# A change to a kernel

A Trainium2 kernel in raw Bass. Each change is traced through the code before it is run; then its result is given, and at the end why.

## The inputs

The reference program's inputs, by name, type and shape:

~~~text
L0_attn_x: float32 [16, 512, 128]
L0_attn_W_in: float32 [128, 512]
L0_attn_b_in: float32 [512]
L0_attn_conv_w: float32 [256, 1, 4]
L0_attn_conv_b: float32 [256]
L0_attn_W_x: float32 [256, 32]
L0_attn_b_x: float32 [32]
L0_attn_W_dt: float32 [256, 256]
L0_attn_b_dt: float32 [256]
L0_attn_A_log: float32 [256, 16]
L0_attn_D: float32 [256]
L0_attn_W_out: float32 [256, 128]
L0_attn_b_out: float32 [128]
L0_ffn_router_w: float32 [8, 128]
L0_ffn_w1: float32 [8, 128, 512]
L0_ffn_b1: float32 [8, 512]
L0_ffn_w2: float32 [8, 512, 128]
L0_ffn_b2: float32 [8, 128]
L1_attn_w_kv: float32 [128, 256]
L1_attn_w_q: float32 [64, 128]
L1_attn_b_q: float32 [64]
L1_attn_w_out: float32 [128, 128]
L1_attn_b_out: float32 [128]
L1_ffn_w_gate: int32 [384, 128]
L1_ffn_w_up: int32 [384, 128]
L1_ffn_w_down: int32 [128, 384]
~~~

## The kernel

This version passes the check below. Parts that the changes do not touch are left out, as marked.

~~~python
import concourse.bass as bass
from concourse import mybir
from contextlib import ExitStack
class Steps:
    def __init__(self, sem, names):
        self.sem, self.names, self.per = sem, list(names), len(names)
    def upto(self, group, name):
        return group * self.per + self.names.index(name) + 1
class Group:
    def __init__(self, off, reg=None, stride=2):
        self.off, self.reg, self.stride, self.par = off, reg, stride, off % 2
    def __add__(self, k):
        return Group(self.off + k, self.reg, self.stride)
    def __sub__(self, k):
        return self + -k
    def __mul__(self, k):
        return k * self.off if self.reg is None else self.reg * (self.stride * k) + k * self.off
    __rmul__ = __mul__
    def __floordiv__(self, k):
        return Group(self.off // k, self.reg, self.stride // k)
    def least(self, k):
        return self.off >= k
def prog(nc, P):
# ... lines 24 to 27 left out
    ALU = mybir.AluOpType
    ACT = mybir.ActivationFunctionType
    AX = mybir.AxisListType
    x = P["L0_attn_x"]
    B, L, D = x.shape
    DI = P["L0_attn_W_dt"].shape[0]
    NH = DI // 128
    N = 16
    TOK = B * L
    TILES = TOK // 128
    E, FF = P["L0_ffn_b1"].shape
    CAP = -(-3 * TOK // (2 * E))
    SLOTS = E * CAP
    EPS = 1e-5
    SEQ = 2
    G = B // SEQ
    GT = SEQ * L
    KT = GT // 128
    TAPS = 4
    PAD = TAPS - 1
    HG = P["w_gateT"].shape[1]
    KH, KF = HG // 128, FF // 128
    HEADS = 16
    QD = D // 2
    QH, DV = QD // HEADS, D // HEADS
    SL = B // 2 + 1
    C8 = 8
    TB = L // 128
    BQ = 4
    ctx = ExitStack()
    with ctx:
        here = [ctx]
        def sb(n, s, d=fp32):
            return here[0].enter_context(nc.sbuf_tensor(n, s, d))
        def pb(n, s, d=fp32):
            return here[0].enter_context(nc.psum_tensor(n, s, d))
        def sem(n):
            return ctx.enter_context(nc.semaphore(n))
        slots_in = nc.dram_tensor("slots_in", (SLOTS, D), fp32, kind="Internal").ap()
        slots_out = nc.dram_tensor("slots_out", (SLOTS, D), fp32, kind="Internal").ap()
# ... lines 68 to 74 left out
        NA, NB = 8, 4
# ... lines 76 to 93 left out
        A = sb("A", [128, NH * N])
# ... lines 95 to 180 left out
        rsA = sb("rsA", [128, B])
# ... lines 182 to 223 left out
        NRM_DVE = Steps(sem("nrm_dve"), ["stats", "aggr", "center"])
        NRM_POOL = Steps(sem("nrm_pool"), ["rstd", "nmr"])
        NRM_ACT = Steps(sem("nrm_act"), ["norm", "t0", "t1"])
        NRM_PE = Steps(sem("nrm_pe"), ["t0", "t1"])
        PRE_DVE = Steps(sem("pre_dve"), [f"conv{h}_{k}" for h in range(NH) for k in range(TAPS - 1)] +
                        ["delta0", "delta1", "w0", "w1"])
        PRE_POOL = Steps(sem("pre_pool"), ["part2", "cut2", "part3", "cast3"])
        PRE_ACT = Steps(sem("pre_act"), ["xh0", "xh1", "xh2", "xh3", "u0", "u1", "z0", "z1", "z2", "z3", "b0", "b1", "cut1",
                                         "dt0", "dt1", "spexp0", "dt2", "dt3", "spexp1", "spln0", "spln1"])
        PRE_PE = Steps(sem("pre_pe"), ["xh0", "xh1", "xh2", "xh3", "z0", "z1", "z2", "z3", "b0", "b1",
                                       "dt0", "dt1", "dt2", "dt3"])
        Z_ACT = Steps(sem("z_act"), ["silu"])
        POST_DVE = Steps(sem("post_dve"), ["yt0", "yt1", "yz0", "yz1", "res0", "res1", "stats", "aggr", "center",
                                           "mx", "lm", "sm", "pr", "eq", "ms", "oh", "oc", "rank",
                                           "base", "kept", "lost", "srow", "sidx", "grow", "gidx", "gw"])
        POST_POOL = Steps(sem("post_pool"), ["rstd", "nmr", "carry"] + [f"pre{k}" for k in range(KT)])
        POST_ACT = Steps(sem("post_act"), ["norm", "t0", "t1", "ex"])
        POST_PE = Steps(sem("post_pe"), ["out0", "out1", "t0", "t1", "logits", "cum"])
        m_exp, m_mul, m_scan, m_bc, m_sum = (sem(n) for n in ("m_exp", "m_mul", "m_scan", "m_bc", "m_sum"))
        NS = NH * N
        UE = CAP // 512
        UNITS = E * UE
        s_we = [sem(f"s_we{i}") for i in range(2)]
        s_xe = [sem(f"s_xe{i}") for i in range(2)]
        s_ye = [sem(f"s_ye{i}") for i in range(2)]
        e_T, e_xT, e_h, e_gelu, e_y, e_add = (sem(n) for n in ("e_T", "e_xT", "e_h", "e_gelu", "e_y", "e_add"))
        s_w3 = sem("s_w3")
        s_wk = sem("s_wk")
        s_gx = [sem(f"s_gx{i}") for i in range(B // BQ)]
        s_fin = sem("s_fin")
        A_JOBS = [f"t{i}" for i in range(4)] + [f"g{i}" for i in range(4)] + ["q0", "q1", "v0", "v1", "v2", "r0", "r1", "k0", "k1"]
        A_DVE = Steps(sem("a_dve"), [f"{n}{i}" for i in range(B // BQ) for n in ("x2_", "stats", "aggr", "center")])
        A_POOL = Steps(sem("a_pool"), [f"{n}{i}" for i in range(B // BQ) for n in ("rstd", "nmr")])
        A_ACT = Steps(sem("a_act"), [f"norm{i}" for i in range(B // BQ)] + A_JOBS)
        A_PE = Steps(sem("a_pe"), A_JOBS)
        T_DVE = Steps(sem("t_dve"), [f"qk{d}" for d in range(QH)] + ["s01", "s23", "s", "max", "sub", "den", "rden"] +
                      [f"{n}{l}" for l in range(BQ) for n in ("pv", "o")] + ["norm"])
        T_ACT = Steps(sem("t_act"), ["exp"])
        B_DVE = Steps(sem("b_dve"), ["x3", "stats", "aggr", "center"])
        B_POOL = Steps(sem("b_pool"), ["rstd", "nmr"])
        B_ACT = Steps(sem("b_act"), ["oT", "norm", "xT"])
        B_PE = Steps(sem("b_pe"), ["oT", "proj", "xT"])
        F_PE = Steps(sem("f_pe"), ["g0", "u0", "g1", "u1", "g2", "u2", "down"])
        F_ACT = Steps(sem("f_act"), [f"silu{k}" for k in range(KH)])
        F_DVE = Steps(sem("f_dve"), [f"h{k}" for k in range(KH)] + ["x4"])
        TU = B // BQ * TB
        def run_units(eng, unit, last):
            body = 2 * UE
            for k in range(body):
                unit(Group(k))
            with eng.Fori(0, UNITS // body - 2) as i:
                for k in range(body):
                    unit(Group(body + k, i, body))
            for k in range(UNITS - body, UNITS):
                unit(Group(k))
            last(Group(UNITS))
        A_PLACES = {1: ["", "", "t0", "t1"], 2: ["t2 t3", "g0 g1", "g2 g3", "q0 q1"], 3: ["v0 v1", "v2 r0", "r1 k0", "k1"]}
        def run_last(chunk, job, unit):
            for i in range(B // BQ):
                chunk(0, i)
            for name in A_JOBS:
                job(0, name)
            def places(t):
                nxt, c = t // BQ + 1, t % BQ
                def row_chunk(i):
                    if nxt < TB and c < 2:
                        chunk(nxt, 2 * c + i)
                def jobs(place):
                    if nxt < TB and c >= 1:
                        for name in A_PLACES[c][place].split():
                            job(nxt, name)
                return row_chunk, jobs
            for t in range(TU + 2):
                unit(t, *places(t))
        NW = P["n_weights"]
        block = ctx.enter_context(nc.Block())
        def tiles(ap):
            return ap.rearrange("b (j p) d -> p (b j) d", p=128)
        JOBS = ([("PRE", f"xh{i}", i % 2, PRE_ACT, f"xh{i}") for i in range(4)] +
# ... lines 303 to 311 left out
        AHEAD = {"POST": -1, "PRE": 1, "NRM": 2, "Z": 0}
        JOB_AT = {(j[0], j[1]): i for i, j in enumerate(JOBS)}
        def bank(stage, name):
            return pJ[JOBS[JOB_AT[stage, name]][2]][:, :]
        def after(eng, period, stage, name):
            at = JOB_AT[stage, name]
            back = [(period, j) for j in JOBS[:at][::-1]] + [(period - 1, j) for j in JOBS[::-1]] + [(period - 2, j) for j in JOBS[::-1]] + [(period - 3, j) for j in JOBS[::-1]]
            for p, j in back:
                q = p + AHEAD[j[0]]
                exists = q.off >= 0 and (p.reg is not None or q.off < G)
                if j[2] == JOBS[at][2] and exists:
                    eng.wait_ge(j[3].sem, j[3].upto(q, j[4]))
                    return
        def settle(eng):
            eng.sem_inc(s_passed, 1)
        def run_groups(eng, main, stages):
            def period(g):
                for n in range(N):
                    if main and (g.reg is not None or 0 <= g.off < G):
                        main(g, n)
                    for stage, aux in stages:
                        q = g + AHEAD[stage]
                        if q.off >= 0 and (q.reg is not None or q.off < G):
                            aux(q, n)
# ... lines 336 to 343 left out
        def _(sp):
            sp.dma_start(xres[:, 0:KT, :], tiles(x)[:, 0:KT, :]).then_inc(s_x, 16)
            sp.dma_start(cols[:, :], P["cols"]).then_inc(s_w, 16)
            sp.dma_start(w_in[:, :], P["L0_attn_W_in"]).then_inc(s_w, 16)
            sp.dma_start(w_dt[:, :, :], P["L0_attn_W_dt"].rearrange("(k p) n -> p k n", p=128)).then_inc(s_w, 16)
            for c in range(3):
                sp.dma_start(w_b[:, :, 32 * c:32 * c + N],
                             P["L0_attn_W_x"][:, N:2 * N].rearrange("(k p) n -> p k n", p=128)).then_inc(s_w, 16)
                sp.dma_start(w_b[:, :, 32 * c + N:32 * c + 2 * N],
                             P["L0_attn_W_x"][:, N:2 * N].rearrange("(k p) n -> p k n", p=128)).then_inc(s_w, 16)
            sp.dma_start(w_out[:, :, :], P["L0_attn_W_out"].rearrange("(k p) n -> p k n", p=128)).then_inc(s_w, 16)
            sp.dma_start(b_out[:, :], P["L0_attn_b_out"].rearrange("(a n) -> a n", a=1)).then_inc(s_w, 16)
            sp.dma_start(rt_w[:, :], P["router_wT"]).then_inc(s_w, 16)
            with sp.Fori(1, G) as g:
                sp.wait_ge(s_x, 16 * g)
                sp.dma_start(xres[:, bass.ds(g * KT, KT), :], tiles(x)[:, bass.ds(g * KT, KT), :]).then_inc(s_x, 16)
            sp.wait_ge(s_zr, 1)
            for k in range(8):
                sp.dma_start(slots_in[k * (SLOTS // 8):(k + 1) * (SLOTS // 8), :].rearrange("(p r) d -> p (r d)", p=128),
                             zero).then_inc(s_zero, 16)
            sp.wait_ge(POST_DVE.sem, POST_DVE.upto(G - 1, "gw"))
            sp.wait_ge(s_scat, 16 * TILES)
            def weights(e):
                par = e.par
                if e.least(2):
                    sp.wait_ge(e_add, (e - 1) * UE)
                one = lambda n: P[n][bass.ds(e * 1, 1)]
                sp.dma_start(w1[par][:, :], one("L0_ffn_w1").rearrange("a d f -> d (a f)")).then_inc(s_we[par], 16)
                sp.dma_start(w2[par][:, :, :], one("L0_ffn_w2").rearrange("a (k p) d -> p (a k) d", p=128)).then_inc(s_we[par], 16)
                sp.dma_start(b1[par][:, :], one("b1T").rearrange("a p k -> p (a k)")).then_inc(s_we[par], 16)
                sp.dma_start(b2[par][:, :], one("L0_ffn_b2").to_broadcast([128, D])).then_inc(s_we[par], 16)
            def load(t):
                if t.least(2):
                    sp.wait_ge(e_T, (t - 2) * 1 + 1)
                sp.dma_start(xe[t.par][:, :, :], slots_in[bass.ds(t * 512, 512), :].rearrange("(k p) d -> p k d", p=128)
                             ).then_inc(s_xe[t.par], 16)
            def unit(t):
                if t.off % UE == 0:
                    weights(t // UE)
                load(t)
            load_w3 = [(wq, "w_qT"), (bq, "bq"), (wo, "w_outT"), (bo, "bo"), (wkr, "wkr"), (mask8, "mask8"), (gi, "w_gateT"), (ui, "w_upT")]
            for dst, name in load_w3:
                sp.dma_start(dst[:, :], P[name]).then_inc(s_w3, 16)
            sp.dma_start(di[:, :, :], P["w_downT"].rearrange("(k p) d -> p k d", p=128)).then_inc(s_w3, 16)
            run_units(sp, unit, lambda t: None)
            for t in range(TU):
                j, c = t // BQ, t % BQ
                sp.wait_ge(F_DVE.sem, F_DVE.upto(t, "x4"))
                src = xres[:, :, :].rearrange("p (b j) d -> p b j d", j=TB)[:, BQ * c:BQ * c + BQ, j, :]
                sp.dma_start(P["out"][BQ * c:BQ * c + BQ, 128 * j:128 * j + 128, :].rearrange("b p d -> p b d"), src).then_inc(s_out, 16)
            sp.wait_ge(s_out, 16 * TU)
        @block.gpsimd
        def _(pool):
# ... lines 397 to 420 left out
            def nrm_aux(q, slot):
                if slot == 10:
                    pool.wait_ge(NRM_DVE.sem, NRM_DVE.upto(q, "center"))
                    pool.tensor_tensor(rstd[:, :], veps[:, :], half, ALU.pow).then_inc(NRM_POOL.sem, 1)
                    pool.wait_ge(NRM_POOL.sem, NRM_POOL.upto(q, "rstd"))
                    pool.tensor_tensor(nmr[:, :], nmean[:, :], rstd[:, :], ALU.mult).then_inc(NRM_POOL.sem, 1)
# ... lines 427 to 441 left out
            def post_aux(q, slot):
# ... lines 443 to 447 left out
                if slot == 13:
# ... lines 449 to 454 left out
                    for k in range(KT):
                        pool.wait_ge(POST_POOL.sem, POST_POOL.upto(q, f"pre{k - 1}" if k else "carry"))
                        pool.tensor_tensor(pre[:, k + 1, :], pre[:, k, :], oh[:, k, :], ALU.add).then_inc(POST_POOL.sem, 1)
                if slot == 15:
                    if not q.least(1):
                        pool.wait_ge(s_zero, 16 * 8)
                    pool.wait_ge(POST_ACT.sem, POST_ACT.upto(q, "norm"))
                    pool.wait_ge(POST_DVE.sem, POST_DVE.upto(q, "sidx"))
                    settle(pool)
# ... lines 464 to 467 left out
            run_groups(pool, None, [("POST", post_aux), ("PRE", pre_aux), ("NRM", nrm_aux)])
            def unit(t):
                if t.least(1):
                    store(t - 1)
            def store(t):
                pool.wait_ge(e_add, (t + 1) * 1)
                settle(pool)
                pool.dma_start(slots_out[bass.ds(t * 512, 512), :].rearrange("(k p) d -> p k d", p=128),
                               ye[t.par][:, :, :]).then_inc(s_ye[t.par], 16)
            run_units(pool, unit, lambda t: store(t - 1))
            pool.wait_ge(s_ye[0], 16 * (UNITS // 2))
            pool.wait_ge(s_ye[1], 16 * (UNITS // 2))
            def gather(j, i):
                if j >= 1:
                    pool.wait_ge(A_DVE.sem, A_DVE.upto(j - 1, f"x2_{i}"))
                for l in range(BQ * i, BQ * i + BQ):
                    pool.indirect_dma_start(out=gx[:, l, :], out_offset=None, in_=slots_out,
                                            in_offset=bass.IndirectOffsetOnAxis(ap=gidx[:, TB * l + j:TB * l + j + 1], axis=0),
                                            bounds_check=SLOTS - 1, oob_is_err=False).then_inc(s_gx[i], 16)
            def chunk(j, i):
                four = slice(BQ * i, BQ * i + BQ)
                if j == 0:
                    gather(0, i)
                pool.wait_ge(A_DVE.sem, A_DVE.upto(j, f"center{i}"))
                pool.tensor_tensor(rsA[:, four], veA[:, four], halfs[:, four], ALU.pow).then_inc(A_POOL.sem, 1)
                pool.wait_ge(A_POOL.sem, A_POOL.upto(j, f"rstd{i}"))
                pool.tensor_tensor(nrA[:, four], nmA[:, four], rsA[:, four], ALU.mult).then_inc(A_POOL.sem, 1)
                if j + 1 < TB:
                    gather(j + 1, i)
            def norm_b(t):
                pool.wait_ge(B_DVE.sem, B_DVE.upto(t, "center"))
                pool.tensor_tensor(rsB[:, :], veB[:, :], halfs[:, 0:BQ], ALU.pow).then_inc(B_POOL.sem, 1)
                pool.wait_ge(B_POOL.sem, B_POOL.upto(t, "rstd"))
                pool.tensor_tensor(nrB[:, :], nmB[:, :], rsB[:, :], ALU.mult).then_inc(B_POOL.sem, 1)
            def last_unit(t, row_chunk, jobs):
                if 1 <= t <= TU:
                    norm_b(t - 1)
                row_chunk(0)
                row_chunk(1)
            run_last(chunk, lambda j, name: None, last_unit)
        @block.scalar
        def _(act):
            act.wait_ge(s_w, 16 * NW)
            act.activation(A[:, :], c_alog, ACT.Exp).then_inc(s_A, 1)
            act.wait_ge(s_A, 1)
            act.mul(A[:, :], A[:, :], -1.0)
# ... lines 514 to 518 left out
            def main(g, n):
                for h in range(NH):
                    s = NH * n + h
                    if s == 0:
                        act.wait_ge(PRE_DVE.sem, PRE_DVE.upto(g, "delta1"))
                    if g.least(1) or s >= NA:
                        act.wait_ge(m_scan, g * NS + s - NA + 1)
                    act.activation(dA[s % NA][:, :, 1:L], dl[g.par][:, h, :].rearrange("p (b t) -> p b t", b=SEQ)[:, :, 1:L],
                                   ACT.Exp, scale=A[:, N * h + n:N * h + n + 1]).then_inc(m_exp, 1)
# ... lines 528 to 543 left out
            def z_aux(q, slot):
                if slot == 5:
                    act.wait_ge(PRE_ACT.sem, PRE_ACT.upto(q, "z3"))
                    d = zs[q.par][:, 1, :]
                    act.activation(d, d, ACT.Silu).then_inc(Z_ACT.sem, 1)
            def pre_aux(q, slot):
# ... lines 550 to 573 left out
                def b_out(c):
                    act.wait_ge(PRE_PE.sem, PRE_PE.upto(q, f"b{c}"))
                    done(act.activation(Bf[:, c * 512:(c + 1) * 512], bank("PRE", f"b{c}")[0:96, :], ACT.Identity, bias=c_bx[0:96]))
                def dt_out(j):
                    h, c = j // 2, j % 2
                    act.wait_ge(PRE_PE.sem, PRE_PE.upto(q, f"dt{j}"))
                    act.activation(dl[par][:, h, c * 512:(c + 1) * 512], bank("PRE", f"dt{j}"), ACT.Abs, bias=c_bdt(h))
                    done(act.activation(wu[par][:, h, c * 512:(c + 1) * 512], bank("PRE", f"dt{j}"), ACT.Relu, bias=c_bdt(h)))
                def softplus(h, func, scale, bias, wait):
                    d = dl[par][:, h, :]
                    act.wait_ge(PRE_ACT.sem, PRE_ACT.upto(q, wait))
                    done(act.activation(d, d, func, scale=scale, bias=bias))
                if slot == 7:
                    act.wait_ge(PRE_ACT.sem, PRE_ACT.upto(q, "u1"))
                    b_out(0)
                if slot == 8:
# ... lines 590 to 625 left out
            run_groups(act, main, [("POST", post_aux), ("PRE", pre_aux), ("Z", z_aux), ("NRM", nrm_aux)])
            def unit(t):
                if t.off % UE == 0:
                    act.wait_ge(s_we[(t // UE).par], (t // UE // 2 + 1) * 64)
                if t.least(2):
                    act.wait_ge(e_y, (t - 1) * 1)
                for k in range(KF):
                    act.wait_ge(e_h, t * KF + k + 1)
                    act.activation(he[t.par][:, k, :], pH[k][:, :], ACT.Gelu,
                                   bias=b1[(t // UE).par][:, k:k + 1]).then_inc(e_gelu, 1)
            run_units(act, unit, lambda t: None)
            def chunk(j, i):
                act.wait_ge(A_POOL.sem, A_POOL.upto(j, f"nmr{i}"))
                for l in range(BQ * i, BQ * i + BQ):
                    last = act.activation(xnA[:, l, :], xres[:, TB * l + j, :], ACT.Identity,
                                          bias=nrA[:, l:l + 1], scale=rsA[:, l:l + 1])
                last.then_inc(A_ACT.sem, 1)
            def job(j, name):
                kind, n = name[0], int(name[1])
                four = slice(4 * n, 4 * n + 4)
                scale, size = 1.0, 512
                if kind == "t":
                    dst = xnAT[:, four, :].rearrange("p l b -> p (l b)")
                if kind == "g":
                    dst = xnG[:, four, :].rearrange("p l b -> p (l b)")
                if kind == "q":
                    dst = q[j % 2][:, 8 * n:8 * n + 8, :].rearrange("p l c -> p (l c)")
                if kind == "r":
                    dst = qG[:, four, :].rearrange("p g b -> p (g b)")
                if kind == "v":
                    w = min(7 * C8, D - 7 * C8 * n)
                    dst, size = vv[j % 2][:, 7 * C8 * n:7 * C8 * n + w, :].rearrange("p c s -> p (c s)"), w * SL
                if kind == "k":
                    dst = kk[j % 2][:, :, :].rearrange("p (c g) s -> p g c s", c=C8)[:, four, :, :]
                    scale, size = float(DV) ** -0.5, 32 * SL
                act.wait_ge(A_PE.sem, A_PE.upto(j, name))
                if name == "q0" and j >= 2:
                    act.wait_ge(T_DVE.sem, T_DVE.upto(BQ * (j - 1) - 1, "norm"))
                src = pA[A_JOBS.index(name) % 2][:, 0:size]
                if kind == "k":
                    src = src.rearrange("p (g c s) -> p g c s", c=C8, s=SL)
                act.activation(dst, src, ACT.Copy, scale=scale).then_inc(A_ACT.sem, 1)
            def exp(t):
                act.wait_ge(T_DVE.sem, T_DVE.upto(t, "sub"))
                act.activation(at[t % 2][:, :, :], at[t % 2][:, :, :], ACT.Exp).then_inc(T_ACT.sem, 1)
            def turned(t):
                act.wait_ge(B_PE.sem, B_PE.upto(t, "oT"))
                act.copy(oT[:, :], pT3[:, :]).then_inc(B_ACT.sem, 1)
            def norm(t):
                act.wait_ge(B_POOL.sem, B_POOL.upto(t, "nmr"))
                for i in range(BQ):
                    l = TB * (BQ * (t % BQ) + i) + t // BQ
                    last = act.activation(xnB[:, i, :], xres[:, l, :], ACT.Identity, bias=nrB[:, i:i + 1], scale=rsB[:, i:i + 1])
                last.then_inc(B_ACT.sem, 1)
            def norm_turned(t):
                act.wait_ge(B_PE.sem, B_PE.upto(t, "xT"))
                act.copy(xnBT[t % 2][:, :], pT3[:, :]).then_inc(B_ACT.sem, 1)
            def silu(t, k):
                act.wait_ge(F_PE.sem, F_PE.upto(t, f"g{k}"))
                if t >= 1:
                    act.wait_ge(F_DVE.sem, F_DVE.upto(t - 1, f"h{k}"))
                act.activation(sg[k][:, :], pG[:, :], ACT.Silu).then_inc(F_ACT.sem, 1)
            def last_unit(t, row_chunk, jobs):
                if 1 <= t <= TU:
                    turned(t - 1)
                if t >= 2:
                    for k in range(KH):
                        silu(t - 2, k)
                jobs(0)
                if t < TU:
                    exp(t)
                if 1 <= t <= TU:
                    norm(t - 1)
                row_chunk(0)
                if 1 <= t <= TU:
                    norm_turned(t - 1)
                jobs(1)
                row_chunk(1)
                jobs(2)
                jobs(3)
            run_last(chunk, job, last_unit)
        @block.vector
        def _(dve):
            def stats(src, st, m, ve, nm, S, q):
                done = lambda i: i.then_inc(S.sem, 1)
                settle(dve)
# ... lines 712 to 739 left out
            def nrm_aux(q, slot):
                if slot == 10:
                    dve.wait_ge(s_x, 16 * (q + 1))
                    stats(lambda k: xres[:, bass.ds(q * KT + k, 1), :], stat, mv, veps, nmean, NRM_DVE, q)
# ... lines 744 to 761 left out
            def post_aux(q, slot):
# ... lines 763 to 767 left out
                if slot == 0:
# ... lines 769 to 771 left out
                    if q.least(1):
                        dve.wait_ge(POST_PE.sem, POST_PE.upto(q - 1, "out1"))
                    dve.wait_ge(Z_ACT.sem, Z_ACT.upto(q, "silu"))
                    for h in range(NH):
                        done(dve.scalar_tensor_tensor(out=yz[:, h, :], in0=u[par][:, h, :], scalar=c_D(h), in1=pY[h][:, :],
# ... lines 777 to 830 left out
            run_groups(dve, main, [("POST", post_aux), ("PRE", pre_aux), ("NRM", nrm_aux)])
            def unit(t):
                if not t.least(1):
                    rows_in(t)
                rows_in(t + 1)
                if t.least(1):
                    rows_out(t - 1)
            def rows_in(t):
                dve.wait_ge(e_T, (t + 1) * 1)
                if t.least(2):
                    dve.wait_ge(e_h, (t - 1) * KF)
                dve.tensor_copy(xeT[t.par][:, :], pT[t.par][:, :]).then_inc(e_xT, 1)
            def rows_out(t):
                dve.wait_ge(e_y, (t + 1) * 1)
                if t.least(2):
                    dve.wait_ge(s_ye[t.par], t // 2 * 16)
                dve.tensor_tensor(ye[t.par][:, :, :], pE[t.par][:, :].rearrange("p (k d) -> p k d", d=D),
                                  b2[(t // UE).par][:, :].unsqueeze(1).to_broadcast([128, 4, D]), ALU.add).then_inc(e_add, 1)
            def unit_last(t):
                if t.least(UNITS - 1) and t.reg is None:
                    rows_out(t - 1)
                else:
                    unit(t)
# ... lines 854 to 860 left out
            def block_stats(S, j, part, tile, st, m, ve, nm):
                done = lambda i: i.then_inc(S.sem, 1)
                for i in range(BQ):
                    last = dve.bn_stats(st[:, i, :], xres[:, tile(i), :])
                done(last)
                dve.wait_ge(S.sem, S.upto(j, "stats" + part))
                for i in range(BQ):
                    last = dve.bn_aggr(m[:, i, :], st[:, i, :])
                done(last)
                dve.wait_ge(S.sem, S.upto(j, "aggr" + part))
                dve.tensor_scalar(ve, m[:, :, 1], EPS, None, ALU.add)
                done(dve.tensor_scalar(nm, m[:, :, 0], -1.0, None, ALU.mult))
            def chunk(j, i):
                dve.wait_ge(s_gx[i], 16 * BQ * (j + 1))
                for l in range(BQ * i, BQ * i + BQ):
                    at_ = TB * l + j
                    last = dve.scalar_tensor_tensor(out=xres[:, at_, :], in0=gx[:, l, :], scalar=gwt[:, at_:at_ + 1],
                                                    in1=xres[:, at_, :], op0=ALU.mult, op1=ALU.add)
                last.then_inc(A_DVE.sem, 1)
                dve.wait_ge(A_DVE.sem, A_DVE.upto(j, f"x2_{i}"))
                if j >= 1:
                    dve.wait_ge(A_POOL.sem, A_POOL.upto(j - 1, f"nmr{i}"))
                four = slice(BQ * i, BQ * i + BQ)
                block_stats(A_DVE, j, str(i), lambda k: TB * (BQ * i + k) + j, stA[:, four, :], mvA[:, four, :], veA[:, four], nmA[:, four])
            def scores(t):
                j, c = t // BQ, t % BQ
                done = lambda i: i.then_inc(T_DVE.sem, 1)
                own = lambda n: dve.wait_ge(T_DVE.sem, T_DVE.upto(t, n))
                dve.wait_ge(A_ACT.sem, A_ACT.upto(j, "k1"))
                if t >= 1:
                    dve.wait_ge(T_DVE.sem, T_DVE.upto(t - 1, "norm"))
                for d in range(QH):
                    qd = q[j % 2][:, BQ * c:BQ * c + BQ, :].rearrange("p l (h d) -> p l h d", d=QH)[:, :, :, d]
# ... lines 894 to 907 left out
                done(dve.tensor_tensor(at[t % 2][:, :, :], s_, am[:, :].unsqueeze(2).to_broadcast([128, BQ * HEADS, SL]), ALU.subtract))
            def weigh(t, l):
                done = lambda i: i.then_inc(T_DVE.sem, 1)
                own = lambda n: dve.wait_ge(T_DVE.sem, T_DVE.upto(t, n))
                a = at[t % 2]
                if l == 0:
                    dve.wait_ge(T_ACT.sem, T_ACT.upto(t, "exp"))
                    done(dve.tensor_reduce(ad[:, :], a[:, :, :], AX.X, ALU.add))
                    own("den")
                    done(dve.reciprocal(ar[:, :], ad[:, :]))
                if l >= 2:
                    own(f"o{l - 2}")
                done(dve.tensor_tensor(pv[l % 2][:, :, :, :],
# ... lines 921 to 931 left out
            def tiles_of(t):
                j, c = t // BQ, t % BQ
                return xres[:, :, :].rearrange("p (b j) d -> p b j d", j=TB)[:, BQ * c:BQ * c + BQ, j, :]
            def x3(t):
                dve.wait_ge(B_PE.sem, B_PE.upto(t, "proj"))
                dve.tensor_tensor(tiles_of(t), tiles_of(t), pP[:, :].rearrange("p (l d) -> p l d", d=D), ALU.add).then_inc(B_DVE.sem, 1)
                dve.wait_ge(B_DVE.sem, B_DVE.upto(t, "x3"))
                if t >= 1:
                    dve.wait_ge(B_POOL.sem, B_POOL.upto(t - 1, "nmr"))
                block_stats(B_DVE, t, "", lambda i: TB * (BQ * (t % BQ) + i) + t // BQ, stB[:, :, :], mvB[:, :, :], veB[:, :], nmB[:, :])
            def hidden(t, k):
                dve.wait_ge(F_ACT.sem, F_ACT.upto(t, f"silu{k}"))
                dve.wait_ge(F_PE.sem, F_PE.upto(t, f"u{k}"))
                if k == 0 and t >= 1:
                    dve.wait_ge(F_PE.sem, F_PE.upto(t - 1, "down"))
                dve.tensor_tensor(hh[:, k, :], sg[k][:, :], pU[(KH * t + k) % 2][:, :], ALU.mult).then_inc(F_DVE.sem, 1)
            def x4(t):
                dve.wait_ge(F_PE.sem, F_PE.upto(t, "down"))
                dve.tensor_tensor(tiles_of(t), tiles_of(t), pD[:, :].rearrange("p (l d) -> p l d", d=D), ALU.add).then_inc(F_DVE.sem, 1)
            def last_unit(t, row_chunk, jobs):
                if t < TU:
                    scores(t)
                if 1 <= t <= TU:
                    x3(t - 1)
                if t >= 2:
                    hidden(t - 2, 0)
                row_chunk(0)
                for l in range(BQ):
                    if t < TU:
                        weigh(t, l)
                    if t >= 2 and l + 1 < KH:
                        hidden(t - 2, l + 1)
                    if l == 1:
                        row_chunk(1)
                if t >= 2:
                    x4(t - 2)
            run_last(chunk, lambda j, name: None, last_unit)
        @block.tensor
        def _(pe):
            pe.wait_ge(s_w, 16 * NW)
            pe.wait_ge(s_sel, 3)
            def bcast(g, n):
                if g.least(1) or n:
                    pe.wait_ge(m_mul, g * NS + NH * n)
                if n == 0:
                    pe.wait_ge(PRE_POOL.sem, PRE_POOL.upto(g, "cast3"))
                for c in range(2):
                    last = pe.matmul(pB[:, c * 512:(c + 1) * 512], sel[:, n, :], Bs[g.par][:, c * 512:(c + 1) * 512],
                                     start=True, stop=True)
                last.then_inc(m_bc, 1)
            def main(g, n):
# ... lines 983 to 988 left out
                for h in range(NH):
# ... lines 990 to 996 left out
                    last.then_inc(m_sum, 1)
            def job(q, stage, name, emit):
                after(pe, q - AHEAD[stage], stage, name)
                emit(bank(stage, name)).then_inc({"NRM": NRM_PE, "PRE": PRE_PE, "POST": POST_PE}[stage].sem, 1)
            def transposed(src, c):
                def emit(out):
                    for k in range(4):
                        last = pe.transpose(out[:, k * 128:(k + 1) * 128], src[:, 4 * c + k, :], ident[:, :])
                    return last
                return emit
            def projected(w, src, c, rows=128):
                def emit(out):
                    for k in range(len(w)):
                        last = pe.matmul(out[0:rows, :], w[k], src[k][:, c * 512:(c + 1) * 512],
                                         start=(k == 0), stop=(k == len(w) - 1))
                    return last
                return emit
            def nrm_aux(q, slot):
                if slot == 12:
                    pe.wait_ge(NRM_ACT.sem, NRM_ACT.upto(q, "norm"))
                    for c in range(2):
                        job(q, "NRM", f"t{c}", transposed(xn, c))
            def pre_aux(q, slot):
                us = [u[q.par][:, k, :] for k in range(NH)]
                if slot in (0, 1):
                    if slot == 0:
                        pe.wait_ge(NRM_ACT.sem, NRM_ACT.upto(q, "t1"))
                    h = slot
                    for c in range(2):
# ... lines 1026 to 1030 left out
                if slot in (6, 7):
                    if slot == 6:
                        pe.wait_ge(PRE_ACT.sem, PRE_ACT.upto(q, "u1"))
                    job(q, "PRE", f"b{slot - 6}", projected([w_b[:, k, :] for k in range(NH)], us, slot - 6, 96))
                if slot in (8, 9, 10, 11):
# ... lines 1036 to 1038 left out
            def post_aux(q, slot):
# ... lines 1040 to 1042 left out
                        def emit(out):
                            for k in range(4):
                                o = out[:, k * 128:(k + 1) * 128]
                                for h in range(NH):
                                    pe.matmul(o, yz[:, h, (4 * c + k) * 128:(4 * c + k + 1) * 128], w_out[:, h, :], start=(h == 0), stop=False)
                                last = pe.matmul(o, ones[0:1, :], b_out[:, :], start=False, stop=True)
                            return last
                        job(q, "POST", f"out{c}", emit)
                if slot in (8, 9):
                    pe.wait_ge(POST_ACT.sem, POST_ACT.upto(q, "norm"))
                    for c in (slot - 8,):
                        job(q, "POST", f"t{c}", transposed(xn2, c))
                if slot == 10:
                    pe.wait_ge(POST_ACT.sem, POST_ACT.upto(q, "t1"))
                    def emit(out):
                        for k in range(KT):
                            last = pe.matmul(out[:, k * E:(k + 1) * E], xn2T[:, k * 128:(k + 1) * 128], rt_w[:, :], start=True, stop=True)
                        return last
# ... lines 1061 to 1064 left out
                    def emit(out):
                        pe.matmul(out[:, 0:KT * E], tri[:, :], oh[:, :, :].rearrange("p k e -> p (k e)"), start=True, stop=False)
                        return pe.matmul(out[:, 0:KT * E], ones[:, :], pre[:, 0:KT, :].rearrange("p k e -> p (k e)"),
                                         start=False, stop=True)
                    job(q, "POST", "cum", emit)
            run_groups(pe, main, [("POST", post_aux), ("PRE", pre_aux), ("NRM", nrm_aux)])
            def unit(t):
                if not t.least(1):
                    turn(t)
                up(t)
                turn(t + 1)
                if t.least(1):
                    down(t - 1)
            def turn(t):
                pe.wait_ge(s_xe[t.par], (t // 2 + 1) * 16)
                if t.least(2):
                    pe.wait_ge(e_xT, (t - 1) * 1)
                for k in range(4):
                    last = pe.transpose(pT[t.par][:, k * 128:(k + 1) * 128], xe[t.par][:, k, :], ident[:, :])
                last.then_inc(e_T, 1)
            def up(t):
                par = (t // UE).par
                pe.wait_ge(e_xT, (t + 1) * 1)
                if t.off % UE == 0:
                    pe.wait_ge(s_we[par], (t // UE // 2 + 1) * 64)
                for k in range(KF):
                    if t.least(1):
                        pe.wait_ge(e_gelu, (t - 1) * KF + k + 1)
                    pe.matmul(pH[k][:, :], w1[par][:, k * 128:(k + 1) * 128], xeT[t.par][:, :], start=True, stop=True).then_inc(e_h, 1)
            def down(t):
                par = (t // UE).par
                pe.wait_ge(e_gelu, (t + 1) * KF)
                if t.least(2):
                    pe.wait_ge(e_add, (t - 1) * 1)
                for i in range(4):
                    for k in range(KF):
                        last = pe.matmul(pE[t.par][:, i * 128:(i + 1) * 128], he[t.par][:, k, i * 128:(i + 1) * 128], w2[par][:, k, :],
                                         start=(k == 0), stop=(k == KF - 1))
                last.then_inc(e_y, 1)
            def unit_last(t):
                if t.least(UNITS - 1) and t.reg is None:
                    up(t)
                    down(t - 1)
                else:
                    unit(t)
            run_units(pe, unit_last, lambda t: down(t - 1))
            pe.wait_ge(s_w3, 16 * 9)
            pe.wait_ge(s_wk, 1)
            def job(j, name):
                i, kind, n = A_JOBS.index(name), name[0], int(name[1])
                o = pA[i % 2]
                if kind == "t":
                    pe.wait_ge(A_ACT.sem, A_ACT.upto(j, f"norm{n}"))
                if i >= 2:
                    pe.wait_ge(A_ACT.sem, A_ACT.upto(j, A_JOBS[i - 2]))
                elif j >= 1:
                    pe.wait_ge(A_ACT.sem, A_ACT.upto(j - 1, A_JOBS[-1]))
                if kind == "t":
                    for m in range(4):
                        last = pe.transpose(o[:, m * 128:(m + 1) * 128], xnA[:, 4 * n + m, :], ident[:, :])
                if kind == "g":
                    for m in range(4):
                        last = pe.transpose(o[:, m * 128:(m + 1) * 128],
                                            xnA[:, :, :].rearrange("p l (c g) -> p g (l c)", c=C8)[:, 4 * n + m, :], ident[:, :])
                if kind == "q":
                    if n == 0:
                        pe.wait_ge(A_ACT.sem, A_ACT.upto(j, "t3"))
                    for m in range(8):
                        o_ = o[:, m * QD:(m + 1) * QD]
                        pe.matmul(o_, xnAT[:, 8 * n + m, :], wq[:, :], start=True, stop=False)
                        last = pe.matmul(o_, ones[0:1, :], bq[:, :], start=False, stop=True)
                if kind == "v":
                    if n == 0:
                        pe.wait_ge(A_ACT.sem, A_ACT.upto(j, "g3"))
                    for m in range(min(7, D // C8 - 7 * n)):
                        last = pe.matmul(o[:, m * C8 * SL:(m + 1) * C8 * SL], xnG[:, 7 * n + m, :],
                                         wk[:, :, :].rearrange("p c s -> p (c s)"), start=True, stop=True)
                if kind == "r":
                    if n == 0:
                        pe.wait_ge(A_ACT.sem, A_ACT.upto(j, "q1"))
                    for m in range(4):
                        last = pe.transpose(o[:, m * 128:(m + 1) * 128],
                                            q[j % 2][:, :, :].rearrange("p l (c g) -> p g (l c)", c=C8)[:, 4 * n + m, :], ident[:, :])
                if kind == "k":
                    pe.wait_ge(A_ACT.sem, A_ACT.upto(j, "r1"))
                    for m in range(4):
                        last = pe.matmul(o[:, m * C8 * SL:(m + 1) * C8 * SL], qG[:, 4 * n + m, :],
                                         wk[:, :, :].rearrange("p c s -> p (c s)"), start=True, stop=True)
                last.then_inc(A_PE.sem, 1)
            def turn_o(t):
                pe.wait_ge(T_DVE.sem, T_DVE.upto(t, "norm"))
                if t >= 1:
                    pe.wait_ge(B_ACT.sem, B_ACT.upto(t - 1, "xT"))
                for i in range(BQ):
                    last = pe.transpose(pT3[:, i * 128:(i + 1) * 128], on[t % 2][:, i, :], ident[:, :])
                last.then_inc(B_PE.sem, 1)
            def proj(t):
                pe.wait_ge(B_ACT.sem, B_ACT.upto(t, "oT"))
                if t >= 1:
                    pe.wait_ge(B_DVE.sem, B_DVE.upto(t - 1, "x3"))
                for i in range(BQ):
                    o_ = pP[:, i * 128:(i + 1) * 128]
                    pe.matmul(o_, oT[:, i * 128:(i + 1) * 128], wo[:, :], start=True, stop=False)
                    last = pe.matmul(o_, ones[0:1, :], bo[:, :], start=False, stop=True)
                last.then_inc(B_PE.sem, 1)
            def turn_x(t):
                pe.wait_ge(B_ACT.sem, B_ACT.upto(t, "norm"))
                for i in range(BQ):
                    last = pe.transpose(pT3[:, i * 128:(i + 1) * 128], xnB[:, i, :], ident[:, :])
                last.then_inc(B_PE.sem, 1)
            def gate(t, k):
                if k == 0:
                    pe.wait_ge(B_ACT.sem, B_ACT.upto(t, "xT"))
                if k >= 1 or t >= 1:
                    pe.wait_ge(F_ACT.sem, F_ACT.upto(t - (k == 0), f"silu{(k - 1) % KH}"))
                pe.matmul(pG[:, :], wg[:, k * 128:(k + 1) * 128], xnBT[t % 2][:, :], start=True, stop=True).then_inc(F_PE.sem, 1)
            def up3(t, k):
                if k >= 2 or t >= 1:
                    pe.wait_ge(F_DVE.sem, F_DVE.upto(t - (k < 2), f"h{(k - 2) % KH}"))
                pe.matmul(pU[(KH * t + k) % 2][:, :], wup[:, k * 128:(k + 1) * 128], xnBT[t % 2][:, :],
                          start=True, stop=True).then_inc(F_PE.sem, 1)
            def down3(t):
                pe.wait_ge(F_DVE.sem, F_DVE.upto(t, f"h{KH - 1}"))
                if t >= 1:
                    pe.wait_ge(F_DVE.sem, F_DVE.upto(t - 1, "x4"))
                for i in range(BQ):
                    for k in range(KH):
                        last = pe.matmul(pD[:, i * 128:(i + 1) * 128], hh[:, k, i * 128:(i + 1) * 128], wd[:, k, :],
                                         start=(k == 0), stop=(k == KH - 1))
                last.then_inc(F_PE.sem, 1)
            def last_unit(t, row_chunk, jobs):
                attn, ffn = 1 <= t <= TU, t >= 2
                if attn:
                    turn_o(t - 1)
                if ffn:
                    gate(t - 2, 0)
                    up3(t - 2, 0)
                if attn:
                    proj(t - 1)
                if ffn:
                    gate(t - 2, 1)
                    up3(t - 2, 1)
                    gate(t - 2, 2)
                jobs(0)
                if attn:
                    turn_x(t - 1)
                if ffn:
                    up3(t - 2, 2)
                jobs(1)
                jobs(2)
                if ffn:
                    down3(t - 2)
                jobs(3)
            run_last(lambda j, i: None, job, last_unit)
_NAMES = ["L0_attn_x", "L0_attn_W_in", "L0_attn_W_dt", "L0_attn_W_x", "L0_attn_W_out", "L0_attn_b_out", "L0_ffn_b1",
          "L0_ffn_w1", "L0_ffn_w2", "L0_ffn_b2"]
def kernel(**inputs):
# ... lines 1222 to 1230 left out
    b_x = _np.tile(_np.tile(a["L0_attn_b_x"][16:32], 2), 4).reshape(128, 1)
# ... lines 1232 to 1243 left out
    put["mask8"] = _np.tile(_np.eye(8, dtype=_np.float32), (16, 1))
# ... lines 1245 to 1247 left out
    P = {n: nc.dram_tensor(f"in_{n}_dram", v.shape, _mybir.dt.from_np(v.dtype), kind="ExternalInput").ap() for n, v in put.items()}
    P["out"] = nc.dram_tensor("out_0_dram", (16, 512, 128), _mybir.dt.float32, kind="ExternalOutput").ap()
# ... lines 1250 to 1254 left out
~~~

## The check

Each version is built for the chip and then run in the instruction-level simulator with its race detector on. The run must end, and the outputs must be finite and agree with the reference within bounds. A version can fail by a data race, a semaphore race, a deadlock, NaN or inf, wrong values, a read of memory that it has not written, or a refusal by the build. The simulator fills memory that was never written with NaN and refuses most reads of bytes that still belong to an earlier tile. The race detector takes semaphore waits and drains, with what follows from them, as order. Queue order serves between TensorE's matmuls and transposes, except in the row-tile case below; on another engine it does not order a compute instruction's write after an earlier compute instruction's read, whatever the distance. It also counts as data races, when nothing orders them, two engines on one PSUM bank and 32-partition quadrant, reads included; two matmuls from different row tiles of one tiling mode into one bank and quadrant; and two Pool instructions in which different Q7 cores both read or both write the same 16 partitions, the cores being counted from each operand's start partition. A wait on an engine's compute instruction covers its earlier compute instructions. Most reads of SBUF or PSUM bytes last written under another tensor's name are refused, padding included.

## Change 1, to the kernel above

~~~diff
--- before.py
+++ after.py
@@ -251,10 +251,11 @@
         s_wk = sem("s_wk")
         s_gx = [sem(f"s_gx{i}") for i in range(B // BQ)]
         s_fin = sem("s_fin")
-        A_JOBS = [f"t{i}" for i in range(4)] + [f"g{i}" for i in range(4)] + ["q0", "q1", "v0", "v1", "v2", "r0", "r1", "k0", "k1"]
+        A_JOBS = "t0 t1 q0 t2 t3 q1 r0 r1 k0 k1 g0 g1 g2 g3 v0 v1 v2".split()
         A_DVE = Steps(sem("a_dve"), [f"{n}{i}" for i in range(B // BQ) for n in ("x2_", "stats", "aggr", "center")])
         A_POOL = Steps(sem("a_pool"), [f"{n}{i}" for i in range(B // BQ) for n in ("rstd", "nmr")])
-        A_ACT = Steps(sem("a_act"), [f"norm{i}" for i in range(B // BQ)] + A_JOBS)
+        A_NRM = Steps(sem("a_nrm"), [f"norm{i}" for i in range(B // BQ)])
+        A_ACT = Steps(sem("a_act"), A_JOBS)
         A_PE = Steps(sem("a_pe"), A_JOBS)
         T_DVE = Steps(sem("t_dve"), [f"qk{d}" for d in range(QH)] + ["s01", "s23", "s", "max", "sub", "den", "rden"] +
                       [f"{n}{l}" for l in range(BQ) for n in ("pv", "o")] + ["norm"])
@@ -263,7 +264,8 @@
         B_POOL = Steps(sem("b_pool"), ["rstd", "nmr"])
         B_ACT = Steps(sem("b_act"), ["oT", "norm", "xT"])
         B_PE = Steps(sem("b_pe"), ["oT", "proj", "xT"])
-        F_PE = Steps(sem("f_pe"), ["g0", "u0", "g1", "u1", "g2", "u2", "down"])
+        F_PE = Steps(sem("f_pe"), ["g0", "u0", "g1", "u1", "g2", "u2"])
+        D_PE = Steps(sem("d_pe"), ["down"])
         F_ACT = Steps(sem("f_act"), [f"silu{k}" for k in range(KH)])
         F_DVE = Steps(sem("f_dve"), [f"h{k}" for k in range(KH)] + ["x4"])
         TU = B // BQ * TB
@@ -277,16 +279,21 @@
             for k in range(UNITS - body, UNITS):
                 unit(Group(k))
             last(Group(UNITS))
-        A_PLACES = {1: ["", "", "t0", "t1"], 2: ["t2 t3", "g0 g1", "g2 g3", "q0 q1"], 3: ["v0 v1", "v2 r0", "r1 k0", "k1"]}
-        def run_last(chunk, job, unit):
+        A_PLACES = {1: ["t0", "t1", "q0", ""], 2: ["t2 t3", "q1", "r0 r1", "k0 k1"], 3: ["g0 g1", "g2 g3", "v0 v1", "v2"]}
+        def run_last(chunk, job, unit, rows_ahead=0):
             for i in range(B // BQ):
                 chunk(0, i)
-            for name in A_JOBS:
+                for name in ["t0", "t1 q0", "t2", "t3"][i].split():
+                    job(0, name)
+            for j in range(1, 1 + rows_ahead):
+                for i in range(B // BQ):
+                    chunk(j, i)
+            for name in A_JOBS[A_JOBS.index("q1"):]:
                 job(0, name)
             def places(t):
                 nxt, c = t // BQ + 1, t % BQ
                 def row_chunk(i):
-                    if nxt < TB and c < 2:
+                    if rows_ahead < nxt < TB and c < 2:
                         chunk(nxt, 2 * c + i)
                 def jobs(place):
                     if nxt < TB and c >= 1:
@@ -486,13 +493,13 @@
                                             bounds_check=SLOTS - 1, oob_is_err=False).then_inc(s_gx[i], 16)
             def chunk(j, i):
                 four = slice(BQ * i, BQ * i + BQ)
-                if j == 0:
-                    gather(0, i)
                 pool.wait_ge(A_DVE.sem, A_DVE.upto(j, f"center{i}"))
                 pool.tensor_tensor(rsA[:, four], veA[:, four], halfs[:, four], ALU.pow).then_inc(A_POOL.sem, 1)
                 pool.wait_ge(A_POOL.sem, A_POOL.upto(j, f"rstd{i}"))
                 pool.tensor_tensor(nrA[:, four], nmA[:, four], rsA[:, four], ALU.mult).then_inc(A_POOL.sem, 1)
-                if j + 1 < TB:
+                for ahead in range(B // BQ if j == 0 and i == B // BQ - 1 else 0):
+                    gather(1, ahead)
+                if 1 <= j < TB - 1:
                     gather(j + 1, i)
             def norm_b(t):
                 pool.wait_ge(B_DVE.sem, B_DVE.upto(t, "center"))
@@ -504,6 +511,8 @@
                     norm_b(t - 1)
                 row_chunk(0)
                 row_chunk(1)
+            for i in range(B // BQ):
+                gather(0, i)
             run_last(chunk, lambda j, name: None, last_unit)
         @block.scalar
         def _(act):
@@ -639,7 +648,7 @@
                 for l in range(BQ * i, BQ * i + BQ):
                     last = act.activation(xnA[:, l, :], xres[:, TB * l + j, :], ACT.Identity,
                                           bias=nrA[:, l:l + 1], scale=rsA[:, l:l + 1])
-                last.then_inc(A_ACT.sem, 1)
+                last.then_inc(A_NRM.sem, 1)
             def job(j, name):
                 kind, n = name[0], int(name[1])
                 four = slice(4 * n, 4 * n + 4)
@@ -686,22 +695,26 @@
                     act.wait_ge(F_DVE.sem, F_DVE.upto(t - 1, f"h{k}"))
                 act.activation(sg[k][:, :], pG[:, :], ACT.Silu).then_inc(F_ACT.sem, 1)
             def last_unit(t, row_chunk, jobs):
-                if 1 <= t <= TU:
+                attn = 1 <= t <= TU
+                if attn:
                     turned(t - 1)
                 if t >= 2:
-                    for k in range(KH):
-                        silu(t - 2, k)
-                jobs(0)
+                    silu(t - 2, 2)
                 if t < TU:
                     exp(t)
-                if 1 <= t <= TU:
+                if attn:
                     norm(t - 1)
+                jobs(0)
                 row_chunk(0)
-                if 1 <= t <= TU:
+                if attn:
                     norm_turned(t - 1)
                 jobs(1)
                 row_chunk(1)
+                if attn:
+                    silu(t - 1, 0)
                 jobs(2)
+                if attn:
+                    silu(t - 1, 1)
                 jobs(3)
             run_last(chunk, job, last_unit)
         @block.vector
@@ -911,6 +924,7 @@
                 own = lambda n: dve.wait_ge(T_DVE.sem, T_DVE.upto(t, n))
                 a = at[t % 2]
                 if l == 0:
+                    dve.wait_ge(A_ACT.sem, A_ACT.upto(t // BQ, "v2"))
                     dve.wait_ge(T_ACT.sem, T_ACT.upto(t, "exp"))
                     done(dve.tensor_reduce(ad[:, :], a[:, :, :], AX.X, ALU.add))
                     own("den")
@@ -943,10 +957,10 @@
                 dve.wait_ge(F_ACT.sem, F_ACT.upto(t, f"silu{k}"))
                 dve.wait_ge(F_PE.sem, F_PE.upto(t, f"u{k}"))
                 if k == 0 and t >= 1:
-                    dve.wait_ge(F_PE.sem, F_PE.upto(t - 1, "down"))
+                    dve.wait_ge(D_PE.sem, D_PE.upto(t - 1, "down"))
                 dve.tensor_tensor(hh[:, k, :], sg[k][:, :], pU[(KH * t + k) % 2][:, :], ALU.mult).then_inc(F_DVE.sem, 1)
             def x4(t):
-                dve.wait_ge(F_PE.sem, F_PE.upto(t, "down"))
+                dve.wait_ge(D_PE.sem, D_PE.upto(t, "down"))
                 dve.tensor_tensor(tiles_of(t), tiles_of(t), pD[:, :].rearrange("p (l d) -> p l d", d=D), ALU.add).then_inc(F_DVE.sem, 1)
             def last_unit(t, row_chunk, jobs):
                 if t < TU:
@@ -965,7 +979,7 @@
                         row_chunk(1)
                 if t >= 2:
                     x4(t - 2)
-            run_last(chunk, lambda j, name: None, last_unit)
+            run_last(chunk, lambda j, name: None, last_unit, rows_ahead=1)
         @block.tensor
         def _(pe):
             pe.wait_ge(s_w, 16 * NW)
@@ -1114,7 +1128,7 @@
                 i, kind, n = A_JOBS.index(name), name[0], int(name[1])
                 o = pA[i % 2]
                 if kind == "t":
-                    pe.wait_ge(A_ACT.sem, A_ACT.upto(j, f"norm{n}"))
+                    pe.wait_ge(A_NRM.sem, A_NRM.upto(j, f"norm{n}"))
                 if i >= 2:
                     pe.wait_ge(A_ACT.sem, A_ACT.upto(j, A_JOBS[i - 2]))
                 elif j >= 1:
@@ -1127,8 +1141,7 @@
                         last = pe.transpose(o[:, m * 128:(m + 1) * 128],
                                             xnA[:, :, :].rearrange("p l (c g) -> p g (l c)", c=C8)[:, 4 * n + m, :], ident[:, :])
                 if kind == "q":
-                    if n == 0:
-                        pe.wait_ge(A_ACT.sem, A_ACT.upto(j, "t3"))
+                    pe.wait_ge(A_ACT.sem, A_ACT.upto(j, f"t{2 * n + 1}"))
                     for m in range(8):
                         o_ = o[:, m * QD:(m + 1) * QD]
                         pe.matmul(o_, xnAT[:, 8 * n + m, :], wq[:, :], start=True, stop=False)
@@ -1191,27 +1204,29 @@
                     for k in range(KH):
                         last = pe.matmul(pD[:, i * 128:(i + 1) * 128], hh[:, k, i * 128:(i + 1) * 128], wd[:, k, :],
                                          start=(k == 0), stop=(k == KH - 1))
-                last.then_inc(F_PE.sem, 1)
+                last.then_inc(D_PE.sem, 1)
             def last_unit(t, row_chunk, jobs):
                 attn, ffn = 1 <= t <= TU, t >= 2
                 if attn:
                     turn_o(t - 1)
                 if ffn:
-                    gate(t - 2, 0)
-                    up3(t - 2, 0)
+                    up3(t - 2, 1)
                 if attn:
                     proj(t - 1)
                 if ffn:
-                    gate(t - 2, 1)
-                    up3(t - 2, 1)
                     gate(t - 2, 2)
                 jobs(0)
+                if ffn:
+                    up3(t - 2, 2)
                 if attn:
                     turn_x(t - 1)
-                if ffn:
-                    up3(t - 2, 2)
                 jobs(1)
+                if attn:
+                    gate(t - 1, 0)
+                    up3(t - 1, 0)
                 jobs(2)
+                if attn:
+                    gate(t - 1, 1)
                 if ffn:
                     down3(t - 2)
                 jobs(3)
~~~

### Trace

1. Hunks in diff order.
- `A_JOBS` is reordered; `pA[i % 2]` follows the new index. `A_NRM` takes the four `norm` steps out of `A_ACT` (17 per block).
- `F_PE` loses `down` (6 per unit); `D_PE` is new.
- `A_PLACES` is reordered; `run_last` interleaves block 0 and gains `rows_ahead`.
- Pool: `gather(0, i)` moves ahead of `run_last`; the four `gather(1, ahead)` follow `chunk(0, 3)`.
- ScalarE: `chunk` increments `A_NRM`; `last_unit` moves the `silu` calls, `exp`, `norm`, `jobs(0)`.
- VectorE: `weigh` waits for `v2`; `hidden` and `x4` use `D_PE`; `rows_ahead=1`.
- TensorE: `t` jobs wait on `A_NRM`, `q` jobs on `t1`/`t3`; `down3` increments `D_PE`; `last_unit` is reordered.

2. Sizes: B=16, L=512, D=128, TB=4, BQ=4, TU=16, KH=3 (three gate names in `F_PE`). `A_DVE` has 16 steps per block, `A_POOL` 8, `A_NRM` 4. Two semaphores are added; the total cannot be formed from the printed lines.

3. Do increments come in the order the names say? Block 0 jobs: t0, t1 q0, t2, t3, then q1 onwards, equal to `A_JOBS`. `A_PLACES` reads t0 t1 q0 | t2 t3 q1 r0 r1 k0 k1 | g0..g3 v0 v1 v2, also equal. TensorE FFN order: unit 1 gives g0, u0, g1 of FFN unit 0; unit 2 gives u1, g2, u2, then g0, u0, g1 of unit 1; unit 17 ends with u1, g2, u2 of unit 15. ScalarE gives silu0, silu1 in unit 1 and silu2 in unit 2. `B_PE` and `B_ACT` keep their order. The counts agree.

4. `pA` banks. Indices run 0..16, so v2 uses `pA[0]` and the next t0 does too; `A_ACT.upto(j - 1, A_JOBS[-1])` guards that, and t1 (index 1) follows t0 on TensorE with v1 read earlier than v2 on ScalarE. q1 (index 5) waits for t3; r0 waits for q1; k0 for r1; v0 for g3. Each source has its writer named in a wait.

5. Gathers. `gather(1, ahead)` waits `A_DVE.upto(0, f"x2_{i}")`, met since Pool has already passed `center3` = 16. `s_gx[i]` goes to 64 for block 0 and 128 for block 1; VectorE waits `16 * BQ * (j + 1)`, and the second batch cannot start before the first is consumed. `gather(2, i)` follows Pool's `chunk(1, i)` and waits for `x2_i` of block 1. No semaphore ambiguity arises here.

6. The VectorE prologue with `rows_ahead=1`: chunk(0,0..3), chunk(1,0..3), then unit 0. `chunk(1, i)` waits `A_POOL.upto(0, f"nmr{i}")` before it overwrites `veA`, `nmA`, which closes that write against Pool's reads. It writes `xres` tiles 4l+1, while ScalarE's block 0 reads tiles 4l.

7. `rsA`/`nrA` have one copy, `[128, B]`, for all blocks. Pool's `chunk(j, i)` writes `rsA[:, four]` after one wait only: `A_DVE.upto(j, f"center{i}")`. ScalarE's `chunk(j - 1, i)` reads the same columns as `scale=rsA[:, l:l + 1]` and `bias=nrA[:, l:l + 1]`. What orders Pool's block 1 write after ScalarE's block 0 read?

8. Before the change, VectorE's `chunk(1, 0)` ran in unit 0 behind `scores(0)`, which waits `A_ACT.upto(0, "k1")`, the last ScalarE step of block 0. Hence `center0` of block 1 carried ScalarE's reads to Pool.

9. After the change, `center0` of block 1 (`A_DVE` = 20) is raised before `scores(0)`. The waits VectorE has passed in these chunks are on `s_gx`, `A_DVE` and `A_POOL`; none is on `A_NRM` or `A_ACT`. The last ScalarE knowledge comes from the expert phase, earlier than `chunk(0, 0)`.

10. Pool's path: gathers, chunk(0,0..3), gather(1,0..3), empty jobs, then unit 0. There `1 <= t` fails, so `norm_b` is skipped; `row_chunk(0)` with Pool's `rows_ahead=0` has 0 < 1 < 4 and c = 0, so `chunk(1, 0)` runs. Pool's waits so far: `s_ye`, `A_DVE`, `A_POOL`. It writes `rsA[:, 0:4]`, then `nrA[:, 0:4]`; `row_chunk(1)` does columns 4:8. ScalarE read columns 0:4 after `A_POOL` ≥ 2 and signalled `A_NRM`, on which only TensorE waits. The Trainium skill, Trainium Architecture — The Big Picture, states that engines run independently and are ordered only by semaphores. No chain leads from the `A_NRM` increment to Pool's write: a write after a read with no order, on every schedule.

11. Columns 8:16. Pool's `chunk(1, 2)` in unit 1 comes after `norm_b(0)`, which waits on `B_DVE` center ← `proj(0)` ← `B_ACT` oT, later on ScalarE than all block 0 chunks. Ordered. For blocks 2 and 3, VectorE's `chunk` follows `scores(4)` or `scores(8)` with its `k1` wait, so those writes are ordered too. The fault is confined to block 1, columns 0:8.

12. `xnA` overwritten while `g` jobs still read it? ScalarE's `chunk(1, 0)` in unit 0 follows its own job v2 of block 0, which waited `A_PE.upto(0, "v2")`; that covers the earlier g transposes. For block 2, the g jobs of block 1 are in unit 3, the chunks in units 4 and 5. This closes.

13. `vv` reads. `scores` waits only to k1, now ahead of v0..v2; `weigh` at `l == 0` adds the `v2` wait. Block 1's v2 is in unit 3, used in unit 4. The body of `weigh` and `scores` is partly left out. Overwrites of `q`, `kk`, `vv` follow `q0`'s wait on `T_DVE` norm of unit 3, still first of those writes.

14. Deadlock in unit 2? TensorE `turn_o(1)` needs norm(1) and xT(0), both from unit 1. `up3(0,1)` has no wait; `gate(0,2)` needs silu1 from unit 1. ScalarE `silu(0,2)` then runs. `up3(0,2)` needs h0, given by `hidden(0,0)` after `x3(1)` ← `proj(1)`, already issued. `gate(1,0)` needs xT(1) and silu2(0). `up3(1,0)` needs h1(0), behind VectorE's `weigh(2,0)` ← `exp(2)`, early on ScalarE. `silu(1,1)` needs h1(0); `down3(0)` needs h2(0), which needs u2. `hidden(1,0)` in unit 3 waits `D_PE` ≥ 1, raised in unit 2. In unit 4, VectorE's `row_chunk(0)` needs `gather(2,0)`, issued in Pool's unit 0. No cycle shows in these trips; `pG` and `pU` reuse keep their `silu` and `h` waits.

15. Weighing. The counts, banks and FFN reorder close. The one fault found is the loss of the `k1` chain in steps 8 to 10: Pool's `tensor_tensor(rsA[:, four], ...)` for block 1 is unordered against ScalarE's block 0 read. It is met in unit 0 of the last phase, ahead of any later trouble, and does not depend on timing. The run is expected to stop with a data race on `rsA`.

Verdict before the run: it fails with a data race (chance of passing: 4 in 100).

### Result

The version failed with a data race.

~~~text
RaceCondition: Single-core race (core 0)
WRITE(rsA) without proper synchronization with prior op READ(rsA) which is Activation instruction #765, but this WRITE is only synchronized with Activation instructions through #764.
Prior Instruction I-2977 : ACT Activation wait:S[a_pool]>=2 out=[dt.float32@xnA_set:[[2048, 128], [1, 128]]] in=[dt.float32@xres_set:[[8192, 128], [1, 128]], dt.float32@nrA_set:[[16, 128], [1, 1]], dt.float32@rsA_set:[[16, 128], [1, 1]], 0] func=ActivationFunctionType.Identity 
Current Instruction I-1062 :  PL TensorTensor wait:S[a_dve]>=20 out=[dt.float32@rsA_set:[[16, 128], [1, 4]]] in=[dt.float32@veA_set:[[16, 128], [1, 4]], dt.float32@halfs_set:[[16, 128], [1, 4]]] op=AluOpType.pow  update:S[a_pool]++1
~~~

## Trying a fix

Steps 7 to 10 found this fault. I-2977 is ScalarE's block 0 norm0 read (`a_pool` >= 2), #765; I-1062 is Pool's block 1 `rsA[:, 0:4]` write (`a_dve` >= 16 + 4 = 20), ordered only through #764. Pool needs `A_NRM` of block j - 1.

~~~diff
--- before.py
+++ after.py
@@ -494,4 +494,6 @@
             def chunk(j, i):
                 four = slice(BQ * i, BQ * i + BQ)
+                if j >= 1:
+                    pool.wait_ge(A_NRM.sem, A_NRM.upto(j - 1, f"norm{i}"))
                 pool.wait_ge(A_DVE.sem, A_DVE.upto(j, f"center{i}"))
                 pool.tensor_tensor(rsA[:, four], veA[:, four], halfs[:, four], ALU.pow).then_inc(A_POOL.sem, 1)
~~~

The new wait comes after ScalarE's four reads of the same columns, so it covers both `rsA` and `nrA`, in every block. `A_NRM` rises on ScalarE alone, in order, and the awaited step precedes the block's jobs, so no cycle appears. No semaphore or space is added. The remaining risk is a hidden fault in the earlier gathers, whose memory is declared in left-out lines, or in the reordered units. Chance of passing: 82 in 100.

The patched version passed the check.

The run confirms the wait and shows no further fault in the simulator; the patched version was not run on a chip. The patch cures the fault and gives up only Pool's unordered head start. The forecast's "the awaited step precedes the block's jobs" is false for `norm1` to `norm3`: in block 0, job t0 comes before `chunk(0, 1)`. No cycle follows from that, since those chunks wait on no Pool write of block 1. In the later blocks job t0 likewise comes before ScalarE's `chunk(j, 2)` and `chunk(j, 3)`, which wait on no Pool write of block j + 1.

## Why change 1 failed

The rule stands in the check: the race detector takes semaphore waits, with what follows from them, as order, and a write needs such a chain from an earlier read on another engine. Before the change the chain ran through `scores(0)`: its wait on `A_ACT.upto(j, "k1")` stood ahead of VectorE's `chunk(1, 0)`. A chip is exposed as well: if ScalarE lags, block 0 rows are normalised with block 1's statistics (not run).

The trace in hindsight. Steps 7 to 10 decided the forecast, and they hold: they name the pair of accesses and the lost `k1` chain. The trace named no second fault; the `nrA` write and columns 4:8 belong to the same one, and the added wait covers them. Step 13 rested partly on the left-out bodies of `scores` and `weigh`, and step 2 inferred KH = 3 from the names in `F_PE`. The patched version differs from the failing one by that wait alone, and its pass settles, for the simulator, the semaphore total, the `vv` reads and the deadlock question of step 14.

To carry over. When one engine's work is moved ahead, list the waits it no longer stands behind, and for each reused buffer rewritten downstream (here the single copies `rsA`, `nrA`) find the semaphore chain from the last reader of the old contents to the new write.
